# A change to a kernel

A Trainium2 kernel in Tile. Each change is traced through the code before it is run; then its result is given, and at the end why.

## The inputs

From the reference program:

~~~python
kernel_name = 'mk_xattn_ffn_d2_seqx_r4_f62e88'
~~~

The reference program's inputs, by name, type and shape:

~~~text
x: float32 [4, 1024, 256]
ctx_768: float32 [4, 64, 192]
mask_BxS2_bk0: bool [4, 64]
L0_xattn_W_q: float32 [256, 512]
L0_xattn_W_k: float32 [192, 512]
L0_xattn_W_v: float32 [192, 512]
L0_xattn_W_o: float32 [512, 256]
L0_xattn_b_o: float32 [256]
L0_ffn_Wr: float32 [256, 8]
L0_ffn_W1: float32 [8, 256, 1024]
L0_ffn_W2: float32 [8, 1024, 256]
L1_xattn_w_q: float32 [256, 1024]
L1_xattn_w_k: float32 [192, 1024]
L1_xattn_w_v: float32 [192, 1024]
L1_xattn_w_o: float32 [1024, 256]
L1_xattn_b_o: float32 [256]
L1_ffn_Wg: float32 [256, 8]
L1_ffn_W11: float32 [8, 256, 512]
L1_ffn_W12: float32 [8, 256, 512]
L1_ffn_W2: float32 [8, 512, 256]
~~~

## The kernel

This version passes the check below. Parts that the changes do not touch are left out, as marked.

~~~python
from contextlib import nullcontext
import concourse.bass as bass
import concourse.tile as tile
from concourse import mybir
from concourse.bass import ds
from concourse.masks import make_identity
F32 = mybir.dt.float32
F16 = mybir.dt.float16
BF16 = mybir.dt.bfloat16
I32 = mybir.dt.int32
U8 = mybir.dt.uint8
AF = mybir.ActivationFunctionType
ALU = mybir.AluOpType
AX = mybir.AxisListType
PSUM = bass.MemoryType.PSUM
DRAM = bass.MemoryType.DRAM
T = 4096
D = 256
NT = T // 128
E = 8
CAP = 640
HA = 384
MAXT = (2 * T + E * 127) // 128
G = 4
DX = D + 2
DV = D + E
XS = 640 // 128 + 1
RG = 8
WAVES = (2 * RG - E + 1, 2 * RG, 2 * RG, MAXT - 6 * RG + E - 1)
EPS = 1e-5
S_X = 2.0 ** 11
S_R = 2.0 ** 8
S_M = 2.0 ** 10
S_P = 2.0 ** 12
S_V = 2.0 ** 8
S_L = S_P * S_V
S_WR = S_L / S_R
S_A = 2.0 ** 10
S_X0 = 2.0 ** 4
S_W0 = 2.0 ** 6
S_H0 = S_X0 * S_W0
S_W1 = 2.0 ** 10
S_H1 = 2.0 ** 8
NEG = -(2.0 ** 100)
TM = {}
def tm(name, default):
    return TM.get(name, default)
class Net:
    def __init__(self, tc, a, out):
        self.tc, self.nc, self.a, self.out = tc, tc.nc, a, out
    def at(self, t, fn, *args):
        self.ev.append((t, len(self.ev), fn, args))
    def core(self, t, fn, *args):
        def go():
            with self.tc.issue_after(self.tail) if self.tail else nullcontext():
                self.tail = fn(*args).ins
        go.__name__ = fn.__name__
        self.at(t, go)
    def emit(self):
        ev, self.ev = self.ev, []
        for _, _, fn, args in sorted(ev, key=lambda x: x[:2]):
            fn(*args)
    def split(self, hi, lo, src, scale):
        nc = self.nc
        r = nc.scalar.activation(hi, src, AF.Copy, scale=scale)
        nc.vector.scalar_tensor_tensor(lo, src, scale, hi, ALU.mult, ALU.subtract)
        return r
    def after(self, i):
        return self.tc.issue_after(i.ins) if i is not None else nullcontext()
    def mm3(self, out, pairs, first=True, last=True):
        nc = self.nc
        n = len(pairs)
        for i, (ah, al, bh, bl) in enumerate(pairs):
            nc.tensor.matmul(out, ah, bh, start=first and i == 0, stop=False)
            nc.tensor.matmul(out, ah, bl, start=False, stop=False)
            r = nc.tensor.matmul(out, al, bh, start=False, stop=last and i == n - 1)
        return r
    def pmm(self):
        return self.ps.tile([128, 512], F32, name="mm", tag="mm", bufs=3)
    def ptr(self):
        return self.ps.tile([128, 512], F32, name="tr", tag="tr", bufs=3)
    def pacc(self):
        return self.ps.tile([128, DV], F32, name="acc", tag="acc", bufs=2)
    def pair_rows(self, t, i):
        return t[i * 128:(i + 2) * 128, :].rearrange("(k p) d -> p k d", p=128)
    def consts(self, cp):
        nc = self.nc
        t = lambda shape, dt, name: cp.tile(shape, dt, name=name)
        iota = lambda o, pat, base, cm: nc.gpsimd.iota(
            o, pattern=pat, base=base, channel_multiplier=cm, allow_small_or_imprecise_dtypes=True)
        self.ident = t([128, 128], F32, "ident")
        make_identity(nc, self.ident)
        nc.scalar.activation(t([128, 1], F32, "warm"), self.ident[:, 0:1], AF.Exp)
        self.mhalf = t([128, RG], F32, "mhalf")
        nc.gpsimd.memset(self.mhalf, -0.5)
        self.onesb = t([1, 128], BF16, "onesb")
        nc.gpsimd.memset(self.onesb, 1.0)
        self.row64 = t([1, 128], F16, "row64")
        nc.gpsimd.memset(self.row64, 0.0)
        nc.gpsimd.memset(self.row64[:, 0:64], 64.0)
        self.ones = t([128, 128], F16, "ones")
        nc.gpsimd.memset(self.ones, 1.0)
        self.triu = t([128, 128], F16, "triu")
        nc.gpsimd.affine_select(self.triu, self.ones, pattern=[[1, 128]], compare_op=ALU.is_ge,
# ... lines 105 to 128 left out
        self.mean = t([128, 128], F32, "mean")
        nc.gpsimd.memset(self.mean, 1.0 / D)
        self.one8 = t([128, E], F32, "one8")
        nc.gpsimd.memset(self.one8, 1.0)
    def ctx_setup(self, cp, st):
        nc = self.nc
        cx = st.tile([128, 2, 192], F32, name="cx")
        nc.sync.dma_start(cx, self.a["ctx_768"].rearrange("b k c -> (b k) c").rearrange("(r p) c -> p r c", p=128))
        self.cTh = cp.tile([96, 2, 256], F16, name="cTh")
        self.cTl = cp.tile([96, 2, 256], F16, name="cTl")
        ps = self.ptr()
        for c in range(2):
            for r in range(2):
                nc.tensor.transpose(ps[0:96, c * 256 + r * 128:c * 256 + r * 128 + 128],
                                    cx[:, r, c * 96:(c + 1) * 96], self.ident)
        v = ps[0:96, :].rearrange("p (c n) -> p c n", c=2)
        self.split(self.cTh, self.cTl, v, S_V)
    def router_setup(self, cp, st, w, name):
        nc = self.nc
        f = st.tile([128, 2, E], F32, name="wr" + name)
        nc.scalar.dma_start(f, w.rearrange("(c p) e -> p c e", p=128))
        ps = self.pacc()
        for c in range(2):
            nc.tensor.matmul(ps[:, 0:E], self.mean, f[:, c, :], start=c == 0, stop=c == 1)
        wr = cp.tile([128, 2, E], F32, name="wrc" + name)
        nc.vector.tensor_tensor(wr, f, ps[:, None, 0:E].to_broadcast([128, 2, E]), ALU.subtract)
        h = cp.tile([128, 2, E], F16, name="wrh" + name)
        l = cp.tile([128, 2, E], F16, name="wrl" + name)
        self.split(h, l, wr, S_WR)
        return wr, h, l
    def block_diagonal(self, st):
        self.bd = {}
        for n in ("kh", "kl", "vh", "vl"):
            t = self.bd[n] = st.tile([128, 4, 4, 2, 64], F16, name="bd" + n)
            self.nc.vector.memset(t[0:64, :, :, 1, :], 0.0)
            self.nc.vector.memset(t[64:128, :, :, 0, :], 0.0)
    def attn_setup(self, st, t0, dt, Mh, Ml, Vh, Vl, wq, wk, wv, wo, bo, wr, first=None):
        nc = self.nc
        s = {}
        def load():
            with self.after(self.xload):
                loads()
        def loads():
            for n, w, shape in (("k", wk, [96, 2, 512]), ("q", wq, [128, 2, 512]), ("v", wv, [96, 2, 512]),
                                ("o", wo, [128, 4, 256])):
                f = s["f" + n] = st.tile(shape, F32, name="w" + n, tag="wf", bufs=4)
                nc.sync.dma_start(f, w.rearrange("(c p) n -> p c n", p=shape[0]))
            if bo is None:
                return
            s["b"] = st.tile([1, DV], F32, name="bo", tag="bo")
            nc.sync.dma_start(s["b"][:, 0:D], bo[None, :])
            s["bc"] = st.tile([128, 2], F32, name="boc", tag="boc")
            nc.sync.dma_start(s["bc"], bo.rearrange("(c p) -> p c", p=128))
        def convert(n):
            for x in "hl":
                s[n + x] = st.tile([96, 2, 512], F16, name="w" + n + x, tag="w" + n + x)
            for c in range(2):
                self.split(s[n + "h"][:, c, :], s[n + "l"][:, c, :], s["f" + n][:, c, :], S_A)
        def convert_o():
            for x in "hl":
                s["o" + x] = st.tile([128, 4, DV], F16, name="wo" + x, tag="wo" + x)
                if bo is not None:
                    s["b" + x] = st.tile([1, DV], F16, name="bo" + x, tag="bo" + x)
            for j in (0, 2):
                self.split(s["oh"][:, j:j + 2, 0:D], s["ol"][:, j:j + 2, 0:D], s["fo"][:, j:j + 2, :], S_A)
        def woT(jj):
            if jj == 0:
                s["oT"] = st.tile([128, 4, 2, 128], F32, name="woT", tag="woT")
            ps = self.ptr()
            for j in range(2):
                for c in range(2):
                    nc.tensor.transpose(ps[:, j * 256 + c * 128:j * 256 + c * 128 + 128],
                                        s["fo"][:, 2 * jj + j, c * 128:(c + 1) * 128], self.ident)
            nc.scalar.copy(s["oT"][:, 2 * jj:2 * jj + 2].rearrange("p j c n -> p (j c n)"), ps)
        def wor():
            ps = self.pacc()
            for j in range(4):
                for c in range(2):
                    nc.tensor.matmul(ps[:, j * E:(j + 1) * E], s["oT"][:, j, c, :], wr()[:, c, :],
                                     start=c == 0, stop=c == 1)
            for c in range(2 if bo is not None else 0):
                nc.tensor.matmul(ps[0:1, 4 * E:5 * E], s["bc"][:, c:c + 1], wr()[:, c, :], start=c == 0, stop=c == 1)
            self.split(s["oh"][:, :, D:], s["ol"][:, :, D:], ps[:, 0:4 * E].rearrange("p (j e) -> p j e", j=4), S_A)
            if bo is None:
                return
            nc.vector.tensor_copy(s["b"][:, D:], ps[0:1, 4 * E:5 * E])
            self.split(s["bh"], s["bl"], s["b"], S_V * S_A / 64.0)
        def wqT(jj):
            if jj == 0:
                for x in "hl":
                    s["q" + x] = st.tile([128, 4, 256], F16, name="wq" + x, tag="wq" + x)
            if True:
                ps = self.ptr()
                for j in range(2):
                    for c in range(2):
                        nc.tensor.transpose(ps[:, j * 256 + c * 128:j * 256 + c * 128 + 128],
                                            s["fq"][:, c, (2 * jj + j) * 128:(2 * jj + j + 1) * 128], self.ident)
                v = ps.rearrange("p (j n) -> p j n", j=2)
                mq = st.tile([128, 2], F32, name="mq", tag="mq", bufs=2)
                nc.vector.tensor_reduce(mq, v, AX.X, ALU.add)
                qc = st.tile([128, 2, 256], F32, name="qc", tag="qc")
                for j in range(2):
                    nc.vector.tensor_scalar(mq[:, j:j + 1], mq[:, j:j + 1], -1.0 / D, None, ALU.mult)
                    nc.scalar.activation(qc[:, j, :], v[:, j, :], AF.Identity, bias=mq[:, j:j + 1])
                js = slice(2 * jj, 2 * jj + 2)
                self.split(s["qh"][:, js, :], s["ql"][:, js, :], qc, S_A)
        def kvT(n, jj):
            ps = self.pmm()
            for j in range(2):
                js = slice((2 * jj + j) * 128, (2 * jj + j + 1) * 128)
                self.mm3(ps[:, j * 256:(j + 1) * 256],
                         [(s[n + "h"][:, c, js], s[n + "l"][:, c, js], self.cTh[:, c, :], self.cTl[:, c, :])
                          for c in range(2)])
            js = slice(2 * jj, 2 * jj + 2)
            for hp in range(2):
                p = slice(hp * 64, hp * 64 + 64)
                for j in range(2):
                    src = ps[p, j * 256:(j + 1) * 256].rearrange("p (b k) -> p b k", b=4)
                    r = self.split(self.bd[n + "h"][p, 2 * jj + j, :, hp, :], self.bd[n + "l"][p, 2 * jj + j, :, hp, :], src,
                                   1.0 / S_A)
            if n == "k":
                self.gate = r
        sm = S_M / (S_V * S_A * 8.0)
        f = lambda t: t.rearrange("p b h k -> p (b h k)")
        def m(j, c, b0):
            ps = self.pmm()
            cs = slice(c * 128, (c + 1) * 128)
            js = slice(j * 128, (j + 1) * 128)
            self.mm3(ps[:, b0 * 128:], [(s["qh"][:, j, cs], s["ql"][:, j, cs], f(self.bd["kh"][:, j, b0:]), f(self.bd["kl"][:, j, b0:]))])
            self.split(Mh[:, b0:, c, js], Ml[:, b0:, c, js], ps[:, b0 * 128:].rearrange("p (b n) -> p b n", n=128), sm)
        def m0(c):
            ps = self.pmm()
            cs = slice(c * 128, (c + 1) * 128)
            for j in range(4):
                self.mm3(ps[:, j * 128:(j + 1) * 128],
                         [(s["qh"][:, j, cs], s["ql"][:, j, cs], f(self.bd["kh"][:, j, 0:1]), f(self.bd["kl"][:, j, 0:1]))])
            self.gate = self.split(Mh[:, 0, c, :], Ml[:, 0, c, :], ps, sm)
        def vo_mm(o, j, b, cs):
            f = lambda t: t[:, j, b].rearrange("p h k -> p (h k)")
            bias = j == 0 and bo is not None
            self.mm3(o, [(f(self.bd["vh"]), f(self.bd["vl"]), s["oh"][:, j, cs], s["ol"][:, j, cs])], last=not bias)
            if bias:
                nc.tensor.matmul(o, self.row64, s["bh"][:, cs], start=False, stop=False)
                nc.tensor.matmul(o, self.row64, s["bl"][:, cs], start=False, stop=True)
        def vr(j):
            ps = self.pacc()
            for b in range(4):
                vo_mm(ps[:, b * E:(b + 1) * E], j, b, slice(D, DV))
            self.split(Vh[:, :, j, D:], Vl[:, :, j, D:], ps[:, 0:4 * E].rearrange("p (b e) -> p b e", b=4), 1.0 / S_A)
        def vo(b, jj):
            ps = self.pmm()
            for j in range(2):
                vo_mm(ps[:, j * 256:(j + 1) * 256], 2 * jj + j, b, slice(0, D))
            js = slice(2 * jj, 2 * jj + 2)
            self.split(Vh[:, b, js, 0:D], Vl[:, b, js, 0:D], ps.rearrange("p (j n) -> p j n", j=2), 1.0 / S_A)
        at = lambda t, fn, *args: self.at(t0 + t * dt, fn, *args)
        self.at(t0 - 10, load)
# ... lines 286 to 312 left out
    def stats(self, t, xs, mv, then=None):
        nc, s = self.nc, {}
        def stat():
            s["st"] = self.sp.tile([128, 2, 6], F32, name="lnst", tag="lnst", bufs=3)
            for k, x in enumerate(xs()):
                nc.vector.bn_stats(s["st"][:, k, :], x)
        def aggr():
            for k, m in enumerate(mv()):
                nc.vector.bn_aggr(m, s["st"][:, k, :])
            if then:
                then()
        self.at(t, stat)
        self.at(t + 0.4, aggr)
    def var_pair(self, t, xs, var):
        nc = self.nc
        def one(k):
            j = self.sp.tile([128, D], BF16, name="junk", tag="junk", bufs=1)
            nm = self.sp.tile([128, 1], F32, name="lnnm", tag="lnnm", bufs=2)
            nc.scalar.activation(j, xs()[k], AF.Copy, scale=-(D ** -1.5), accum_out=nm)
            nc.scalar.activation(j, xs()[k], AF.Square, scale=D ** -0.5, bias=nm, accum_out=var()[:, k:k + 1])
        def gated(k):
            with self.after(self.gate):
                one(k)
        self.at(t, gated, 0)
        self.at(t + 0.5, gated, 1)
    def rstd(self, out, var, scale):
        nc = self.nc
        nc.gpsimd.tensor_scalar(out, var, EPS, scale ** -2, ALU.add, ALU.mult)
        nc.gpsimd.tensor_tensor(out, out, self.mhalf[:, 0:out.shape[-1]], ALU.pow)
    def xT_pair(self, t, xn, out, core):
        nc, s = self.nc, {}
        def tr():
            s["ps"] = self.ptr()
            v = s["ps"].rearrange("p (c t n) -> p c t n", c=2, t=2)
            for k, x in enumerate(xn()):
                for c in range(2):
                    r = nc.tensor.transpose(v[:, c, k, :], x[:, c * 128:(c + 1) * 128], self.ident)
            return r
        f = lambda t: t.rearrange("p c t n -> p (c t n)")
        def hi():
            s["h"] = self.sp.tile([128, 2, 2, 128], F16, name="xTh", tag="xTh", bufs=4)
            nc.scalar.activation(f(s["h"]), s["ps"], AF.Copy, scale=S_R)
        def lo():
            l = self.sp.tile([128, 2, 2, 128], F16, name="xTl", tag="xTl", bufs=4)
            nc.vector.scalar_tensor_tensor(f(l), s["ps"], S_R, f(s["h"]), ALU.mult, ALU.subtract)
            out(s["h"], l)
# ... lines 359 to 361 left out
    def attn_unit(self, a, t, x, rs, m, bias, acc, first, last, wr=None, lg=None, res=None, fused=False):
        nc, s = self.nc, {}
        flat = lambda t: t.rearrange("p h k -> p (h k)")
        def sim():
            s["sim"] = self.pmm()
            (xh, xl), (Mh, Ml, _, _) = x(), m()
            r = self.mm3(s["sim"], [(xh[:, c, :], xl[:, c, :], Mh[:, c, :], Ml[:, c, :]) for c in range(2)],
                         last=bias is None)
            if bias is not None:
                r = nc.tensor.matmul(s["sim"], self.onesb, bias(), start=False, stop=True)
            return r
        def mx():
            s["e"] = self.ep.tile([128, 8, 64], F32, name="e", tag="e", bufs=self.nbuf)
            nc.scalar.copy(flat(s["e"]), s["sim"])
            s["mx"] = self.sp.tile([128, 8], F32, name="mx", tag="mx", bufs=4)
            nc.vector.tensor_reduce(s["mx"], s["sim"].rearrange("p (h k) -> p h k", h=8), AX.X, ALU.max)
        def sub():
            nc.gpsimd.tensor_tensor(s["e"], s["e"], s["mx"][:, :, None].to_broadcast([128, 8, 64]), ALU.subtract)
        def exp():
            nc.scalar.activation(s["e"], s["e"], AF.Exp, scale=rs())
        def add():
            s["sm"] = self.sp.tile([128, 8], F32, name="sme", tag="sme", bufs=4)
            nc.vector.tensor_reduce(s["sm"], s["e"], AX.X, ALU.add)
            nc.vector.reciprocal(s["sm"], s["sm"])
        def mul():
            nc.gpsimd.tensor_tensor(s["e"], s["e"], s["sm"][:, :, None].to_broadcast([128, 8, 64]), ALU.mult)
        def tr():
            ef = flat(s["e"])
            s["pt"] = self.ptr()
            for j in range(4):
                r = nc.tensor.transpose(s["pt"][:, j * 128:(j + 1) * 128], ef[:, j * 128:(j + 1) * 128], self.ident)
            return r
        def hi():
            s["ph"] = self.ep.tile([128, 512], F16, name="ph", tag="ph", bufs=self.nbuf - 1)
            nc.scalar.activation(s["ph"], s["pt"], AF.Copy, scale=S_P)
        def lo():
            s["pl"] = self.ep.tile([128, 512], F16, name="pl", tag="pl", bufs=self.nbuf - 1)
            nc.vector.scalar_tensor_tensor(s["pl"], s["pt"], S_P, s["ph"], ALU.mult, ALU.subtract)
        def out():
            _, _, Vh, Vl = m()
            js = lambda j: slice(j * 128, (j + 1) * 128)
            mm = [(acc(), s["ph"][:, js(j)], s["pl"][:, js(j)], Vh[:, j, :], Vl[:, j, :]) for j in range(4)]
            if last:
                (xh, xl), (wh, wl) = x(), wr()
                mm[1:1] = [(acc()[:, D:], xh[:, c, :], xl[:, c, :], wh[:, c, :], wl[:, c, :]) for c in range(2)]
            for i, (o, ah, al, bh, bl) in enumerate(mm):
                r = self.mm3(o, [(ah, al, bh, bl)], first=first and i == 0, last=last and i == len(mm) - 1)
            return r
        def evac():
            if fused:
                nc.vector.scalar_tensor_tensor(res(), acc()[:, 0:D], 1.0 / S_L, res(), ALU.mult, ALU.add)
            else:
                s["y"] = self.sp.tile([128, D], F32, name="ao", tag="ao", bufs=2)
                nc.scalar.activation(s["y"], acc()[:, 0:D], AF.Copy, scale=1.0 / S_L)
            nc.vector.tensor_copy(lg(), acc()[:, D:])
        def resid():
            nc.gpsimd.tensor_tensor(res(), s["y"], res(), ALU.add)
# ... lines 419 to 430 left out
        def step():
            if not done[0]:
                try:
                    next(gen)
                except StopIteration:
                    done[0] = True
        for k in range(70):
            self.at(t + k * dt, step)
        def finish():
            for _ in gen:
                pass
        self.at(t + 70 * dt, finish)
    def first_max(self, r, L, tag, oh=None):
        nc, rp = self.nc, self.rp
        B = [128, RG, E]
        mx = rp.tile([128, RG], F32, name="lmx" + tag, tag="lmx" + tag)
        nc.vector.tensor_reduce(mx, L, AX.X, ALU.max)
        yield
        eq = rp.tile(B, F32, name="eq", tag="eq")
# ... lines 450 to 459 left out
    def prefix(self, oh, carry):
        nc = self.nc
        cnt = self.pacc()[:, 0:RG * E].rearrange("p (t e) -> p t e", e=E)
        nc.tensor.matmul(cnt, self.triu, oh, start=True, stop=False)
        nc.tensor.matmul(cnt, self.ones, carry[:, None, :].to_broadcast([128, RG, E]), start=False, stop=False)
        for k in range(RG - 1):
            n = RG - 1 - k
            nc.tensor.matmul(cnt[:, k + 1:, :], self.ones, oh[:, k:k + 1, :].to_broadcast([128, n, E]),
                             start=False, stop=k == RG - 2)
        return cnt
    def count(self, oh, carry):
        nc = self.nc
        s = self.rp.tile([128, E], F32, name="cs", tag="cs")
        nc.vector.tensor_reduce(s, oh.rearrange("p t e -> p e t"), AX.X, ALU.add)
        nc.vector.tensor_tensor(carry, carry, s, ALU.add)
    def l0_attention(self, t0, P):
        nc, a = self.nc, self.a
        S = [dict() for _ in range(NT)]
# ... lines 478 to 480 left out
        def load(g):
            grp[g] = self.sp.tile([128, G, DX], F32, name="xg", tag="xg", bufs=5)
            self.xload = nc.sync.dma_start(
                grp[g][:, :, 0:D], a["x"][g * G * 128:(g + 1) * G * 128, :].rearrange("(k p) d -> p k d", p=128))
        def var(i):
            if "v" not in S[i]:
                S[i]["v"] = self.sp.tile([128, 2], F32, name="lnv", tag="lnv", bufs=1)
            return S[i]["v"]
        def rs(i):
            r = self.sp.tile([128, 2], F32, name="lnrs", tag="lnrs", bufs=3)
            self.rstd(r, S[i]["v"], 1.0 / (S_R * S_M))
            for k in range(2):
                S[i + k]["rs"] = r[:, k:k + 1]
        def put(i, h, l):
            for k in range(2):
                S[i + k]["xT"] = (h[:, :, k, :], l[:, :, k, :])
        def acc(i):
            if "acc" not in S[i]:
                S[i]["acc"] = self.pacc()
            return S[i]["acc"]
        def store(i):
            nc.sync.dma_start(self.pair_rows(self.X1, i), grp[i // G][:, i % G:i % G + 2, :])
            nc.gpsimd.tensor_copy(self.mv1[:, i:i + 2, :], grp[i // G][:, i % G:i % G + 2, D:DX])
        def lgr(r):
            if r not in lg:
                lg[r] = self.rp.tile([128, RG, E], F32, name="lg", tag="lg", bufs=2)
            return lg[r]
# ... lines 508 to 528 left out
    def l0_route(self, lg, r):
        nc, rp = self.nc, self.rp
        B = [128, RG, E]
        R = dict(rv=rp.tile([128, RG], F32, name="rv", tag="rv"), oh=rp.tile(B, F16, name="oh", tag="oh"))
# ... lines 533 to 536 left out
        t3 = rp.tile(B, F32, name="t3", tag="t3")
        nc.vector.tensor_tensor(t3, cnt, oh, ALU.mult)
        yield
        pos = rp.tile([128, RG], F32, name="pos", tag="pos")
# ... lines 541 to 544 left out
        ge = rp.tile(B5, F32, name="ge5", tag="ge5")
        nc.vector.tensor_tensor(ge, pos[:, :, None].to_broadcast(B5), self.thr, ALU.is_gt)
        yield
        ch = rp.tile([128, RG], F32, name="ch", tag="ch")
        nc.vector.tensor_reduce(ch, ge, AX.X, ALU.add)
        yield
        lf = rp.tile([128, RG], F32, name="lf", tag="lf")
        nc.vector.scalar_tensor_tensor(lf, ch, -128.0, pos, ALU.mult, ALU.add)
        hf = rp.tile([128, RG], F32, name="hf", tag="hf")
# ... lines 554 to 563 left out
        t = lambda n: rp.tile([128, RG], F32, name=n, tag=n)
# ... lines 565 to 570 left out
        nc.scalar.activation(lg, lg, AF.Exp, scale=1.0 / S_L)
        kept, row, q1 = t("kept"), t("row"), t("q1")
# ... lines 573 to 580 left out
        pm = t("pm")
        nc.vector.tensor_reduce(pm, lg, AX.X, ALU.add)
        g.tensor_tensor(row, row, self.tok[:, c], ALU.subtract)
        yield
        nc.vector.reciprocal(pm, pm)
        g.tensor_tensor(row, row, kept, ALU.mult)
        nc.vector.tensor_tensor(self.crowi[:, c], row, self.tok[:, c], ALU.add)
        yield
        g.tensor_tensor(pm, pm, rs, ALU.subtract)
        g.tensor_tensor(pm, pm, kept, ALU.mult)
        g.tensor_tensor(self.cfac[:, c], pm, rs, ALU.add)
# ... lines 592 to 595 left out
    def l0_table(self):
        nc = self.nc
        ps = self.pacc()
        for t in range(NT):
            nc.tensor.matmul(ps[:, 0:E * XS], self.olo[:, t, :], self.ohi[:, t, :], start=t == 0, stop=t == NT - 1)
        nc.vector.tensor_scalar(self.gidx, ps[:, 0:E * XS], 2048.0, None, ALU.add)
    def l0_experts(self, t0, P, wps, hp, xp):
        nc, a = self.nc, self.a
        half = (0, HA), (HA, CAP)
        X = [dict() for _ in range(E)]
        def weights(e):
            s, wp = X[e], wps[e % 2]
            for x in "hl":
                s["w1" + x] = wp.tile([128, 2, 1024], F16, name="w1" + x, tag="w1" + x)
                s["w2" + x] = wp.tile([128, 8, D], F16, name="w2" + x, tag="w2" + x)
            w1 = a["L0_ffn_W1"][e].rearrange("(c p) n -> p c n", p=128)
            w2 = a["L0_ffn_W2"][e].rearrange("(f p) n -> p f n", p=128)
            for c in range(2):
                f = wps[0].tile([128, 1024], F32, name="wst", tag="wst", bufs=2)
                nc.sync.dma_start(f, w1[:, c, :])
                self.split(s["w1h"][:, c, :], s["w1l"][:, c, :], f, S_W0)
            for c in range(2):
                f = wps[0].tile([128, 4, D], F32, name="wst", tag="wst", bufs=2)
                nc.sync.dma_start(f, w2[:, 4 * c:4 * c + 4, :])
                self.split(s["w2h"][:, 4 * c:4 * c + 4, :], s["w2l"][:, 4 * c:4 * c + 4, :], f, S_W0)
        def gather(e):
            X[e]["xr"] = []
            for k in range(5):
                xr = wps[0].tile([128, DX], F32, name="exr", tag="exr", bufs=5)
                nc.gpsimd.indirect_dma_start(
                    out=xr[:, :], out_offset=None, in_=self.X1,
                    in_offset=bass.IndirectOffsetOnAxis(ap=self.gidx[:, e * XS + k:e * XS + k + 1], axis=0))
                X[e]["xr"].append(xr)
        def norm(e):
            for xr in X[e]["xr"]:
                rs = wps[0].tile([128, 1], F32, name="ers", tag="ers", bufs=5)
                self.rstd(rs, xr[:, D + 1:D + 2], 1.0)
                nc.vector.tensor_scalar(xr[:, 0:D], xr[:, 0:D], xr[:, D:D + 1], rs, ALU.subtract, ALU.mult)
        def xT(e):
            s = X[e]
            s["xh"] = xp.tile([128, 2, CAP], F16, name="exh", tag="exh")
            s["xl"] = xp.tile([128, 2, CAP], F16, name="exl", tag="exl")
            for kk in range(0, 5, 2):
                n = min(2, 5 - kk)
                ps = self.ptr()
                v = ps.rearrange("p (c n) -> p c n", c=2)
                for k in range(n):
                    for c in range(2):
                        nc.tensor.transpose(v[:, c, k * 128:(k + 1) * 128],
                                            s["xr"][kk + k][:, c * 128:(c + 1) * 128], self.ident)
                q = slice(kk * 128, (kk + n) * 128)
                self.split(s["xh"][:, :, q], s["xl"][:, :, q], v[:, :, 0:n * 128], S_X0)
        def g1(e, q):
            s = X[e]
            lo, hi = half[q]
            n = hi - lo
            hh = s["hh", q] = hp.tile([128, 8, HA], F16, name="hh", tag="hh")
            hl = s["hl", q] = hp.tile([128, 8, HA], F16, name="hl", tag="hl")
# ... lines 654 to 660 left out
        def g2(e, q):
            s = X[e]
            lo, hi = half[q]
            for k in range((hi - lo) // 128):
# ... lines 665 to 668 left out
                y = hp.tile([128, DX], F32, name="ey", tag="ey", bufs=2)
# ... lines 670 to 687 left out
    def l1_attention(self, U, K, vp):
        nc = self.nc
        S = [dict() for _ in range(NT)]
        grp, mv, rg, mg = {}, {}, {}, {}
        NBT = NT // 4
        xs = lambda i: grp[i // 2][:, i % 2, 0:D]
        mvx = lambda i: mvg(i // RG)[:, i % RG, 0:2]
        def mvg(r):
            if r not in mg:
                mg[r] = self.rp.tile([128, RG, 2 + E], F32, name="mg", tag="mg", bufs=2)
            return mg[r]
        def load_mv(b, u):
            t = []
            for n, src, shape in (("m1", self.M1, [128, 2, 512]), ("v1", self.V1, [128, 4, DV])):
                for i in range(2):
                    m = vp.tile(shape, F16, name=n + "hl"[i], tag=n + "hl"[i])
                    nc.sync.dma_start(m.rearrange("p c n -> p (c n)"), src[i, b, u])
                    t.append(m)
            mv[b, u] = t
        def load(g):
            grp[g] = self.sp.tile([128, 2, DX], F32, name="xg", tag="xg", bufs=5)
            nc.sync.dma_start(grp[g], self.pair_rows(self.X1, 2 * g))
        def gather(i):
            y = S[i]["gy"] = self.sp.tile([128, DX], F32, name="gy", tag="gy", bufs=3)
            nc.gpsimd.indirect_dma_start(
                out=y[:, :], out_offset=None, in_=self.EO[0:T + E * HA, :] if (i + 1) * 128 <= HA else self.EO,
                in_offset=bass.IndirectOffsetOnAxis(ap=self.crowi[:, i:i + 1], axis=0))
        def combine(i):
            y = S[i]["gy"][:, 0:D]
            nc.scalar.activation(y, y, AF.Identity, scale=self.cfac[:, i:i + 1], bias=self.cadd[:, i:i + 1])
            nc.vector.tensor_tensor(xs(i), xs(i), y, ALU.add)
        def var(i):
            if "v" not in S[i]:
                S[i]["v"] = self.sp.tile([128, 2], F32, name="lnv", tag="lnv", bufs=1)
            return S[i]["v"]
        def rs(i):
            r = self.sp.tile([128, 2], F32, name="lnrs", tag="lnrs", bufs=3)
            self.rstd(r, S[i]["v"], 1.0 / (S_R * S_M))
            for k in range(2):
                S[i + k]["rs"] = r[:, k:k + 1]
        def put(i, h, l):
            for k in range(2):
                S[i + k]["xT"] = (h[:, :, k, :], l[:, :, k, :])
        def acc(i):
            if "acc" not in S[i]:
                S[i]["acc"] = self.pacc()
            return S[i]["acc"]
        def rgr(r):
            if r not in rg:
                rg[r] = self.rp.tile([128, RG, E], F32, name="lg", tag="lg", bufs=2)
            return rg[r]
        def store(i):
            dst = self.out[i * 128:(i + 2) * 128, :]
            nc.sync.dma_start(self.pair_rows(self.XN2, i)[:, :, 0:D], grp[i // 2][:, :, 0:D])
            nc.sync.dma_start(dst.rearrange("(k p) d -> p k d", p=128), grp[i // 2][:, :, 0:D])
        def route(r):
            yield from self.l1_route(rgr(r), r, mvg(r)[:, :, 1], mvg(r)[:, :, 2:])
            nc.sync.dma_start(
                self.XN2[r * RG * 128:(r + 1) * RG * 128, D:].rearrange("(k p) d -> p k d", p=128), mvg(r))
# ... lines 747 to 775 left out
    def l1_route(self, lg, r, var, gates):
# ... lines 777 to 779 left out
        oh2 = rp.tile(B2, F16, name="oh2", tag="oh2")
        rv2 = rp.tile([128, 2, RG], F32, name="rv2", tag="rv2")
        R = dict(oh=oh2[:, 0], rv=rv2[:, 0, :])
        yield from self.first_max(R, lg, "a")
        mx = R["mx"]
        l2 = rp.tile(B, F32, name="l2", tag="l2")
        nc.vector.scalar_tensor_tensor(l2, oh2[:, 0], NEG, lg, ALU.mult, ALU.add)
        yield
        R = dict(oh=oh2[:, 1], rv=rv2[:, 1, :])
        yield from self.first_max(R, l2, "b")
        oh = rp.tile(B, F16, name="oh12", tag="oh12")
# ... lines 791 to 794 left out
        t3 = rp.tile(B2, F32, name="t3", tag="t3")
        nc.vector.tensor_tensor(t3, cnt[:, None, :, :].to_broadcast(B2), oh2, ALU.mult)
        yield
        pos = rp.tile([128, 2, RG], F32, name="pos", tag="pos")
# ... lines 799 to 801 left out
        si = rp.tile([128, 2, RG], I32, name="si", tag="si")
        nc.vector.tensor_scalar(si, pos, -1.0, None, ALU.add)
        yield
        hi = rp.tile([128, 2, RG], I32, name="shi", tag="shi")
        nc.vector.tensor_scalar(hi, si, 7, None, ALU.arith_shift_right)
        lo = rp.tile([128, 2, RG], I32, name="slo", tag="slo")
        nc.vector.tensor_scalar(lo, si, 127, None, ALU.bitwise_and)
        yield
        hf = rp.tile([128, 2, RG], F32, name="hf", tag="hf")
        nc.vector.scalar_tensor_tensor(hf, rv2, -float(T // 128), hi, ALU.mult, ALU.add)
        lf = rp.tile([128, 2, RG], F32, name="lf", tag="lf")
# ... lines 813 to 815 left out
        rs = rp.tile([128, RG], F32, name="rs3", tag="rs3")
# ... lines 817 to 820 left out
        nc.scalar.activation(lg, lg, AF.Exp, scale=1.0 / S_L)
        yield
        sm = rp.tile([128, RG], F32, name="pm", tag="pm")
# ... lines 824 to 828 left out
        t4 = rp.tile(B, F32, name="t4", tag="t4")
# ... lines 830 to 840 left out
        for k in range(RG):
            t = r * RG + k
            for i in range(2):
                ol = rp.tile([128, 128], F16, name="ol", tag="ol", bufs=4)
                nc.vector.tensor_scalar(ol, self.iota[:, 0:128], lf[:, i, k:k + 1], self.tokv1[:, t:t + 1],
                                        ALU.is_equal, ALU.mult)
                oi = rp.tile([128, 256], F16, name="oi", tag="oi", bufs=4)
# ... lines 848 to 852 left out
    def l1_counts(self, rp, add):
        nc = self.nc
        ps = self.pacc()
        nc.tensor.matmul(ps[:, 0:E], self.ones, self.carry1, start=True, stop=True)
        ci = rp.tile([128, E], I32, name="ci", tag="ci")
        nc.vector.tensor_scalar(ci, ps[:, 0:E], float(add), None, ALU.add)
        nc.vector.tensor_scalar(ci, ci, 7, None, ALU.arith_shift_right)
        nt = rp.tile([128, E], F32, name="nt", tag="nt")
        nc.vector.tensor_copy(nt, ci)
        return nt
    def l1_plan(self, rp, n, nt, done, name, plan):
        nc, kp = self.nc, self.kp
        B = [128, n, E]
        end = rp.tile([128, E], F32, name="end", tag="end")
        nc.vector.tensor_tensor_scan(end, self.one8, nt, 0.0, ALU.mult, ALU.add)
        adj = rp.tile([128, E], F32, name="adj", tag="adj")
# ... lines 869 to 873 left out
        ge = rp.tile(B, F32, name="ge", tag="ge")
        nc.vector.tensor_tensor(ge, it[:, :, None].to_broadcast(B), end[:, None, :].to_broadcast(B), ALU.is_ge)
        et = rp.tile([128, n], F32, name="et", tag="et")
        nc.vector.tensor_reduce(et, ge, AX.X, ALU.add)
        nc.vector.tensor_scalar(et, et, float(E - 1), None, ALU.min)
        etab = kp.tile([128, n], I32, name="etab" + name)
        nc.vector.tensor_copy(etab, et)
        ohE = kp.tile(B, F32, name="ohE" + name)
# ... lines 882 to 884 left out
        c = rp.tile([128, n], F32, name="c", tag="c")
# ... lines 886 to 890 left out
        t16 = rp.tile([128, 256], F16, name="t16", tag="t16")
        nc.vector.tensor_copy(t16, pt[:, 0:256])
        ps = self.pacc()
        for h in range(2):
            sel = rp.tile([128, n], F16, name="sel", tag="sel", bufs=2)
            nc.vector.tensor_scalar(sel, c, self.iota_p[:, h:h + 1], None, ALU.is_equal)
            nc.tensor.matmul(ps[:, 0:n], t16[:, h * 128:(h + 1) * 128], sel, start=h == 0, stop=h == 1)
        v = rp.tile([128, n], F32, name="v", tag="v")
        nc.vector.tensor_copy(v, ps[:, 0:n])
        occ = rp.tile([128, n], F32, name="occ", tag="occ")
        nc.vector.tensor_scalar(occ, v, 0.0, None, ALU.is_equal)
        g0 = rp.tile([128, n], F32, name="g0", tag="g0")
        nc.vector.tensor_scalar(g0, v, 0.0, None, ALU.is_gt)
        nc.vector.tensor_tensor(v, v, g0, ALU.subtract)
        pad = rp.tile([128, 1], F32, name="pad", tag="pad")
        nc.vector.tensor_scalar(pad, self.iota_p[:, 0:1], float(T - 2048), None, ALU.add)
        nc.vector.scalar_tensor_tensor(v, occ, pad[:, 0:1], v, ALU.mult, ALU.add)
        sidx = kp.tile([128, n], I32, name="sidx" + name)
        nc.vector.tensor_scalar(sidx, v, 2048.0, None, ALU.add)
        plan.update(etab=etab, sidx=sidx, ohE=ohE, end=end)
    def plan(self, w, plan):
# ... lines 912 to 916 left out
        if not last:
            d = self.rp.tile([128, E], F32, name="dn", tag="dn")
# ... lines 919 to 923 left out
            else:
                self.done = self.kp.tile([128, E], F32, name="done")
                nc.vector.tensor_copy(self.done, d)
    def l1_weights(self, st, e):
        nc, a, W = self.nc, self.a, self.W
        for n, w in (("1", a["L1_ffn_W11"]), ("2", a["L1_ffn_W12"])):
            f = st.tile([128, 2, 512], F32, name="lst", tag="wst", bufs=2)
            nc.sync.dma_start(f, w[e].rearrange("(c p) n -> p c n", p=128))
            self.split(W[n + "h"][:, e], W[n + "l"][:, e], f, S_W1)
        f = st.tile([128, 4, 256], F32, name="lst", tag="wst", bufs=2)
        nc.sync.dma_start(f, a["L1_ffn_W2"][e].rearrange("(j p) n -> p j n", p=128))
        self.split(W["oh"][:, e], W["ol"][:, e], f, S_W1)
    def l1_experts(self, times, hp, plan, src, out, deep=0):
        nc, W = self.nc, self.W
        n = len(times)
        S = [dict() for _ in range(n)]
        last = {}
        def reg(t):
            ld = lambda: nc.tensor.value_load(plan["etab"][0:1, t:t + 1], min_val=0, max_val=E - 1)
            if t - 3 in last:
                with self.tc.issue_after(last[t - 3].ins):
                    S[t]["e"] = ld()
            else:
                S[t]["e"] = ld()
        def w(t, k, i):
            return W[k][:, ds(S[t]["e"], 1), i, :].rearrange("p a n -> p (a n)")
        def gather(t):
            s = S[t]
            s["xr"] = hp().tile([128, DX + E], F32, name="gx", tag="gx", bufs=3 + deep)
            nc.gpsimd.indirect_dma_start(
                out=s["xr"][:, :], out_offset=None, in_=src,
                in_offset=bass.IndirectOffsetOnAxis(ap=plan["sidx"][:, t:t + 1], axis=0))
        def rstd(t):
            S[t]["rs"] = hp().tile([128, 1], F32, name="grs", tag="grs", bufs=3)
            self.rstd(S[t]["rs"], S[t]["xr"][:, D + 1:DX], 1.0)
        def norm(t):
            x = S[t]["xr"]
            nc.vector.tensor_scalar(x[:, 0:D], x[:, 0:D], x[:, D:D + 1], S[t]["rs"], ALU.subtract, ALU.mult)
        def xT(t):
            s = S[t]
            s["ps"] = self.ptr()
            for c in range(2):
                r = nc.tensor.transpose(s["ps"][:, c * 128:(c + 1) * 128], s["xr"][:, c * 128:(c + 1) * 128], self.ident)
            return r
        def xhi(t):
            s = S[t]
            s["xh"] = hp().tile([128, 256], F16, name="gxh", tag="gxh", bufs=3 + deep)
            nc.scalar.activation(s["xh"], s["ps"][:, 0:256], AF.Copy, scale=S_X)
        def xlo(t):
            s = S[t]
            s["xl"] = hp().tile([128, 256], F16, name="gxl", tag="gxl", bufs=3 + deep)
            nc.vector.scalar_tensor_tensor(s["xl"], s["ps"][:, 0:256], S_X, s["xh"], ALU.mult, ALU.subtract)
        def gate(t):
            s = S[t]
            s["g"] = hp().tile([128, 1], F32, name="gt", tag="gt", bufs=4)
            g8 = hp().tile([128, E], F32, name="g8", tag="g8", bufs=4)
            nc.vector.tensor_tensor(g8, s["xr"][:, DX:], plan["ohE"][:, t, :], ALU.mult)
            nc.vector.tensor_reduce(s["g"], g8, AX.X, ALU.add)
        js = lambda j: slice(j * 128, (j + 1) * 128)
        sc = 1.0 / (S_X * S_W1)
        def gv(t, k):
            s = S[t]
            s[k] = self.pmm()
            return self.mm3(s[k], [(s["xh"][:, js(c)], s["xl"][:, js(c)], w(t, k + "h", c), w(t, k + "l", c))
                                   for c in range(2)])
        def silu(t):
            s = S[t]
            s["s"] = hp().tile([128, 512], F32, name="gs", tag="gs", bufs=1 + deep)
            nc.scalar.activation(s["s"], s["1"], AF.Silu, scale=sc)
        def mul(t):
            s = S[t]
            s["h"] = hp().tile([128, 512], F32, name="gh", tag="gh", bufs=2 + deep)
            nc.vector.scalar_tensor_tensor(s["h"], s["2"], sc, s["s"], ALU.mult, ALU.mult)
        def hT(t):
            s = S[t]
            s["pt"] = self.ptr()
            for j in range(4):
                r = nc.tensor.transpose(s["pt"][:, js(j)], s["h"][:, js(j)], self.ident)
            return r
        def hhi(t):
            s = S[t]
            s["hh"] = hp().tile([128, 512], F16, name="ghh", tag="ghh", bufs=2 + deep)
            nc.scalar.activation(s["hh"], s["pt"], AF.Copy, scale=S_H1)
        def hlo(t):
            s = S[t]
            s["hl"] = hp().tile([128, 512], F16, name="ghl", tag="ghl", bufs=2 + deep)
            nc.vector.scalar_tensor_tensor(s["hl"], s["pt"], S_H1, s["hh"], ALU.mult, ALU.subtract)
        def g2(t):
            s = S[t]
            s["acc"] = self.pacc()[:, 0:D]
            last[t] = self.mm3(s["acc"], [(s["hh"][:, js(j)], s["hl"][:, js(j)], w(t, "oh", j), w(t, "ol", j))
                                          for j in range(4)])
            return last[t]
        def scatter(t):
            s = S[t]
            y = hp().tile([128, D], F32, name="gyo", tag="gyo", bufs=2 + deep)
            nc.vector.tensor_scalar(y, s["acc"], s["g"][:, 0:1], 1.0 / (S_H1 * S_W1), ALU.mult, ALU.mult)
            nc.gpsimd.indirect_dma_start(
                out=out, out_offset=bass.IndirectOffsetOnAxis(ap=plan["sidx"][:, t:t + 1], axis=0),
                in_=y[:, :], in_offset=None, compute_op=ALU.add)
# ... lines 1024 to 1031 left out
    def build(self, upto=9):
# ... lines 1033 to 1035 left out
        def pool(name, bufs=1, side=None, **kw):
            pools.append(tc.alloc_tile_pool(name=name, bufs=bufs, side=side, **kw))
            return pools[-1]
        def free(*ps):
            for p in ps:
                pools.remove(p)
                p.release()
# ... lines 1043 to 1046 left out
    def phases(self, upto, pool, free):
# ... lines 1048 to 1050 left out
        self.EO = dp.tile([T + E * CAP, DX], F32, name="EO")
        self.X1 = self.EO[0:T, :]
        self.XN2 = dp.tile([T + 128, DX + E], F32, name="XN2")
        self.M1 = dp.tile([2, 4, 2, 128, 1024], F16, name="M1")
        self.V1 = dp.tile([2, 4, 2, 128, 4 * DV], F16, name="V1")
        self.ps = pool("ps", space=PSUM)
        kp = self.kp = pool("const", side="left", **sb)
        mv = pool("mv", 1, side="right", **sb)
        st = pool("stp", side="right", **sb)
        self.sp = self.ep = pool("at0", side="left", **sb)
        self.rp = pool("rt0", side="left", **sb)
        mvt = lambda: (mv.tile([128, 4, 2, 512], F16, name="mh", tag="mh"),
                       mv.tile([128, 4, 2, 512], F16, name="ml", tag="ml"),
                       mv.tile([128, 4, 4, DV], F16, name="vh", tag="vh"),
                       mv.tile([128, 4, 4, DV], F16, name="vl", tag="vl"))
        self.Mh, self.Ml, self.Vh, self.Vl = mvt()
        self.consts(kp)
        self.gate = self.xload = None
# ... lines 1069 to 1073 left out
        def small():
            self.Wr0 = self.router_setup(kp, st, a["L0_ffn_Wr"], "0")
            self.Wr1 = self.router_setup(kp, st, a["L1_ffn_Wg"], "1")
            m8 = kp.tile([1, 4, 64], U8, name="m8")
            nc.scalar.dma_start(m8, a["mask_BxS2_bk0"][None, :, :])
            mb = kp.tile([1, 4, 64], F32, name="mb")
            nc.gpsimd.tensor_scalar(mb, m8, -NEG, NEG, ALU.mult, ALU.add)
            self.mbias = kp.tile([1, 4, 512], BF16, name="mbias")
            nc.gpsimd.tensor_copy(self.mbias.rearrange("o b (h k) -> o b h k", h=8),
                                  mb[:, :, None, :].to_broadcast([1, 4, 8, 64]))
            for n in ("carry0", "carry1"):
                setattr(self, n, kp.tile([128, E], F16, name=n))
                nc.vector.memset(getattr(self, n), 0.0)
            self.tab1 = kp.tile([128, 256], F32, name="tab1")
            nc.vector.memset(self.tab1, 0.0)
            self.crowi = kp.tile([128, NT], I32, name="crowi")
            self.cfac = kp.tile([128, NT], F32, name="cfac")
            self.cadd = kp.tile([128, NT], F32, name="cadd")
            self.mv1 = kp.tile([128, NT, 2], F32, name="mv1")
            self.gidx = kp.tile([128, E * XS], I32, name="gidx")
            zz = st.tile([128, DX + E], F32, name="zz")
# ... lines 1095 to 1098 left out
        self.olo = self.rp.tile([128, NT, 128], F16, name="olo", bufs=1)
        self.ohi = self.rp.tile([128, NT, E * XS], F16, name="ohi", bufs=1)
# ... lines 1101 to 1107 left out
        hp = pool("h0", 2, side="left", **sb)
# ... lines 1109 to 1111 left out
        def spill(u, t):
            for i in range(2):
                nc.sync.dma_start(self.M1[i, :, u].rearrange("b p n -> p b n"), t[i].rearrange("p b c n -> p b (c n)"))
                nc.sync.dma_start(self.V1[i, :, u].rearrange("b p n -> p b n"),
                                  t[2 + i].rearrange("p b j n -> p b (j n)"))
# ... lines 1117 to 1123 left out
        def walloc():
            free(st, mv)
            w1 = pool("w1", side="right", **sb)
            self.W = W = {}
            for n in "12":
                for x in "hl":
                    W[n + x] = w1.tile([128, E, 2, 512], F16, name="w" + n + x)
            for x in "hl":
                W["o" + x] = w1.tile([128, E, 4, 256], F16, name="wo" + x)
# ... lines 1133 to 1140 left out
        hp = pool("h1", 2, side="left", **sb)
# ... lines 1142 to 1144 left out
        pads.tile([128, int(tm("pad", 512))], F32, name="pad")
# ... lines 1146 to 1148 left out
        K = [int(tm(f"K{w}", 2 * RG * (w + 1) + (12, 7, 7)[w])) for w in range(3)] + [2 * NT]
# ... lines 1150 to 1159 left out
        for w in range(3):
            t, e = max(U[K[w]] + tm("ee", 0.0), self.routed[w] + 15.5), U[K[w + 1]] + tm("ee", 0.0) if w < 2 else end
            P = (e - t) / n[w]
# ... lines 1163 to 1169 left out
        def switch_pools():
            free(vp, self.sp, pads, self.ep)
            lp.append(pool("h2", 2, side="left", **sb))
# ... lines 1173 to 1177 left out
_INS = ["x", "ctx_768", "mask_BxS2_bk0", "L0_xattn_W_q", "L0_xattn_W_k", "L0_xattn_W_v", "L0_xattn_W_o",
        "L0_xattn_b_o", "L0_ffn_Wr", "L0_ffn_W1", "L0_ffn_W2", "L1_xattn_w_q", "L1_xattn_w_k", "L1_xattn_w_v",
        "L1_xattn_w_o", "L1_xattn_b_o", "L1_ffn_Wg", "L1_ffn_W11", "L1_ffn_W12", "L1_ffn_W2"]
def kernel(**inputs):
# ... lines 1182 to 1186 left out
    for name in _INS:
# ... lines 1188 to 1191 left out
        a[name] = nc.dram_tensor("in_" + name, v.shape, mybir.dt.from_np(v.dtype), kind="ExternalInput").ap()
    out = nc.dram_tensor("out_0", (T + 128, D), F32, kind="ExternalOutput").ap()
# ... lines 1194 to 1198 left out
~~~

## The check

Each version is built for the chip and then run in the instruction-level simulator with its race detector on. The run must end, and the outputs must be finite and agree with the reference within bounds. A version can fail by a data race, a semaphore race, a deadlock, NaN or inf, wrong values, a read of memory that it has not written, or a refusal by the build. The simulator fills memory that was never written with NaN and refuses most reads of bytes that still belong to an earlier tile. Tile gives a tile its slot at its first write; tiles of one tag take their slots in the order in which the code first writes them, while other ready work may be reordered; a deadlock over slots is found when the kernel is built.

## Change 1, to the kernel above

~~~diff
--- before.py
+++ after.py
@@ -65,6 +65,11 @@
         r = nc.scalar.activation(hi, src, AF.Copy, scale=scale)
         nc.vector.scalar_tensor_tensor(lo, src, scale, hi, ALU.mult, ALU.subtract)
         return r
+    def split_w(self, hi, lo, src, scale):
+        nc = self.nc
+        nc.scalar.activation(src, src, AF.Copy, scale=scale)
+        nc.scalar.copy(hi, src)
+        nc.gpsimd.tensor_tensor(lo, src, hi, ALU.subtract)
     def after(self, i):
         return self.tc.issue_after(i.ins) if i is not None else nullcontext()
     def mm3(self, out, pairs, first=True, last=True):
@@ -158,7 +163,9 @@
         return wr, h, l
     def block_diagonal(self, st):
         self.bd = {}
-        for n in ("kh", "kl", "vh", "vl"):
+        for n in ("kh", "kl"):
+            self.bd[n] = st.tile([128, 4, 4, 64], F16, name="bd" + n)
+        for n in ("vh", "vl"):
             t = self.bd[n] = st.tile([128, 4, 4, 2, 64], F16, name="bd" + n)
             self.nc.vector.memset(t[0:64, :, :, 1, :], 0.0)
             self.nc.vector.memset(t[64:128, :, :, 0, :], 0.0)
@@ -217,21 +224,20 @@
             if jj == 0:
                 for x in "hl":
                     s["q" + x] = st.tile([128, 4, 256], F16, name="wq" + x, tag="wq" + x)
-            if True:
-                ps = self.ptr()
-                for j in range(2):
-                    for c in range(2):
-                        nc.tensor.transpose(ps[:, j * 256 + c * 128:j * 256 + c * 128 + 128],
-                                            s["fq"][:, c, (2 * jj + j) * 128:(2 * jj + j + 1) * 128], self.ident)
-                v = ps.rearrange("p (j n) -> p j n", j=2)
-                mq = st.tile([128, 2], F32, name="mq", tag="mq", bufs=2)
-                nc.vector.tensor_reduce(mq, v, AX.X, ALU.add)
-                qc = st.tile([128, 2, 256], F32, name="qc", tag="qc")
-                for j in range(2):
-                    nc.vector.tensor_scalar(mq[:, j:j + 1], mq[:, j:j + 1], -1.0 / D, None, ALU.mult)
-                    nc.scalar.activation(qc[:, j, :], v[:, j, :], AF.Identity, bias=mq[:, j:j + 1])
-                js = slice(2 * jj, 2 * jj + 2)
-                self.split(s["qh"][:, js, :], s["ql"][:, js, :], qc, S_A)
+            ps = self.ptr()
+            for j in range(2):
+                for c in range(2):
+                    nc.tensor.transpose(ps[:, j * 256 + c * 128:j * 256 + c * 128 + 128],
+                                        s["fq"][:, c, (2 * jj + j) * 128:(2 * jj + j + 1) * 128], self.ident)
+            v = ps.rearrange("p (j n) -> p j n", j=2)
+            mq = st.tile([128, 2], F32, name="mq", tag="mq", bufs=2)
+            nc.vector.tensor_reduce(mq, v, AX.X, ALU.add)
+            qc = st.tile([128, 2, 256], F32, name="qc", tag="qc")
+            for j in range(2):
+                nc.vector.tensor_scalar(mq[:, j:j + 1], mq[:, j:j + 1], -1.0 / D, None, ALU.mult)
+                nc.scalar.activation(qc[:, j, :], v[:, j, :], AF.Identity, bias=mq[:, j:j + 1])
+            js = slice(2 * jj, 2 * jj + 2)
+            self.split(s["qh"][:, js, :], s["ql"][:, js, :], qc, S_A)
         def kvT(n, jj):
             ps = self.pmm()
             for j in range(2):
@@ -239,29 +245,33 @@
                 self.mm3(ps[:, j * 256:(j + 1) * 256],
                          [(s[n + "h"][:, c, js], s[n + "l"][:, c, js], self.cTh[:, c, :], self.cTl[:, c, :])
                           for c in range(2)])
-            js = slice(2 * jj, 2 * jj + 2)
+            if n == "k":
+                js = slice(2 * jj, 2 * jj + 2)
+                self.gate = self.split(self.bd["kh"][:, js].rearrange("p j b k -> p (j b k)"),
+                                       self.bd["kl"][:, js].rearrange("p j b k -> p (j b k)"), ps, 1.0 / S_A)
+                return
             for hp in range(2):
                 p = slice(hp * 64, hp * 64 + 64)
                 for j in range(2):
                     src = ps[p, j * 256:(j + 1) * 256].rearrange("p (b k) -> p b k", b=4)
-                    r = self.split(self.bd[n + "h"][p, 2 * jj + j, :, hp, :], self.bd[n + "l"][p, 2 * jj + j, :, hp, :], src,
-                                   1.0 / S_A)
-            if n == "k":
-                self.gate = r
+                    self.split(self.bd["vh"][p, 2 * jj + j, :, hp, :], self.bd["vl"][p, 2 * jj + j, :, hp, :], src,
+                               1.0 / S_A)
         sm = S_M / (S_V * S_A * 8.0)
-        f = lambda t: t.rearrange("p b h k -> p (b h k)")
+        def m_mm(o, j, c, bs):
+            cs = slice(c * 128, (c + 1) * 128)
+            for hp in range(2):
+                p = slice(hp * 64, hp * 64 + 64)
+                self.mm3(o[:, :, hp, :], [(s["qh"][p, j, cs], s["ql"][p, j, cs],
+                                           self.bd["kh"][p, j, bs], self.bd["kl"][p, j, bs])])
         def m(j, c, b0):
             ps = self.pmm()
-            cs = slice(c * 128, (c + 1) * 128)
             js = slice(j * 128, (j + 1) * 128)
-            self.mm3(ps[:, b0 * 128:], [(s["qh"][:, j, cs], s["ql"][:, j, cs], f(self.bd["kh"][:, j, b0:]), f(self.bd["kl"][:, j, b0:]))])
+            m_mm(ps.rearrange("p (b h k) -> p b h k", b=4, h=2)[:, b0:], j, c, slice(b0, 4))
             self.split(Mh[:, b0:, c, js], Ml[:, b0:, c, js], ps[:, b0 * 128:].rearrange("p (b n) -> p b n", n=128), sm)
         def m0(c):
             ps = self.pmm()
-            cs = slice(c * 128, (c + 1) * 128)
             for j in range(4):
-                self.mm3(ps[:, j * 128:(j + 1) * 128],
-                         [(s["qh"][:, j, cs], s["ql"][:, j, cs], f(self.bd["kh"][:, j, 0:1]), f(self.bd["kl"][:, j, 0:1]))])
+                m_mm(ps[:, j * 128:(j + 1) * 128].rearrange("p (b h k) -> p b h k", b=1, h=2), j, c, slice(0, 1))
             self.gate = self.split(Mh[:, 0, c, :], Ml[:, 0, c, :], ps, sm)
         def vo_mm(o, j, b, cs):
             f = lambda t: t[:, j, b].rearrange("p h k -> p (h k)")
@@ -605,6 +615,7 @@
         X = [dict() for _ in range(E)]
         def weights(e):
             s, wp = X[e], wps[e % 2]
+            split = self.split_w if e < int(tm("0nw", 2)) else self.split
             for x in "hl":
                 s["w1" + x] = wp.tile([128, 2, 1024], F16, name="w1" + x, tag="w1" + x)
                 s["w2" + x] = wp.tile([128, 8, D], F16, name="w2" + x, tag="w2" + x)
@@ -613,11 +624,11 @@
             for c in range(2):
                 f = wps[0].tile([128, 1024], F32, name="wst", tag="wst", bufs=2)
                 nc.sync.dma_start(f, w1[:, c, :])
-                self.split(s["w1h"][:, c, :], s["w1l"][:, c, :], f, S_W0)
+                split(s["w1h"][:, c, :], s["w1l"][:, c, :], f, S_W0)
             for c in range(2):
                 f = wps[0].tile([128, 4, D], F32, name="wst", tag="wst", bufs=2)
                 nc.sync.dma_start(f, w2[:, 4 * c:4 * c + 4, :])
-                self.split(s["w2h"][:, 4 * c:4 * c + 4, :], s["w2l"][:, 4 * c:4 * c + 4, :], f, S_W0)
+                split(s["w2h"][:, 4 * c:4 * c + 4, :], s["w2l"][:, 4 * c:4 * c + 4, :], f, S_W0)
         def gather(e):
             X[e]["xr"] = []
             for k in range(5):
~~~

### Trace

1. The hunks, in order.
- `split_w` is new: ScalarE scales `src` in place, ScalarE copies it to `hi`, GpSimd writes `lo = src - hi`.
- `block_diagonal`: `bd["kh"]`, `bd["kl"]` become [128, 4, 4, 64] F16 and lose their memsets; `vh`, `vl` are unchanged.
- `wqT`: `if True:` removed, indentation only.
- `kvT`: for `n == "k"` one `split` of the whole `pmm` tile into `bd["kh"][:, js]`, `bd["kl"][:, js]`, which sets `self.gate`; the `v` path names its tiles directly.
- `m_mm` is new; `m` and `m0` call it. Two `mm3` groups per call, operands on partitions 0-63 and 64-127, outputs in one `mm` PSUM tile.
- `weights(e)`: experts 0 and 1 use `split_w` on the `wst` staging tiles.

2. Operands of `split_w`. `f` is an SBUF F32 tile from `wps[0]`; `w1h`, `w1l`, `w2h`, `w2l` are SBUF F16 tiles. Does GpSimd touch PSUM? Its operands are `lo`, `src`, `hi`, all in SBUF, so no. Shapes agree: [128, 1024] for `w1`, [128, 4, 256] for `w2`. `src` is written by the DMA, rewritten in place, read by the copy and by the subtract; each access is on a pool tile, so Tile orders them. The value is `src*64 - hi`, as in `split`, and 64 is a power of two, so the in-place scaling is exact. `self.split` is called in `weights` only for its effect, so the missing return value costs nothing.

3. Slots of `wst`, `bufs=2`. For e = 0 the four staging tiles are first written in code order: w1 c=0, w1 c=1, w2 c=0, w2 c=1. The third needs the slot of the first, whose last reader is now the GpSimd subtract. That subtract depends only on the first tile's DMA, the two ScalarE instructions and the slot of `w1l`, which `split` needed too. The printed lines form no cycle; the event times of `l0_experts` are left out.

4. Are the K tiles fully written without the memsets? `kvT("k", jj)` fills `ps[:, 0:256]` and `ps[:, 256:512]`, 128 partitions each, with columns (j, b, k) = 2 x 4 x 64. The destination `bd["kh"][:, js]` is [128, 2, 4, 64], contiguous, and flattens to 512 in the same order. jj = 0 writes j = 0, 1 and jj = 1 writes j = 2, 3, on all partitions. The calls that schedule `kvT` are left out and the diff leaves them alone. The removed memsets were four VectorE writes whose only dependants were accesses of the old K tiles. No unwritten byte is read once both calls have run.

5. The `v` path. `self.bd["vh"][p, 2 * jj + j, :, hp, :]` equals the old `n + "h"` form for `n == "v"`, and `r` was used only for `k`. `self.gate` is still a ScalarE instruction, the activation returned by `split`.

6. Arithmetic of `m_mm`. The old product contracted over 128 partitions against a block-diagonal K: column block h was non-zero only on partitions 64h to 64h+63. The new code contracts `s["qh"][p, j, cs]` ([64, 128]) with `bd["kh"][p, j, bs]` ([64, nb, 64]) into `o[:, :, hp, :]`. The sums are the same. Both operands start at the same partition, 0 or 64, so the row position is consistent.

7. Columns written. In `m0(c)`, j = 0: hp = 0 writes columns 0-63, hp = 1 writes 64-127. j = 1: 128-191 and 192-255. j = 3: 384-447 and 448-511. All 512 columns are written before `split` reads `ps`. In `m` the value of `b0` is left out; for b0 = 1, hp = 0 writes 128-191, 256-319, 384-447 and hp = 1 writes 192-255, 320-383, 448-511, which covers `ps[:, 128:]`.

8. Do the written-bits break a sum? Each `mm3` issues `start=True` on its first matmul and accumulates with two more. The hp = 1 start clears the bits of the whole bank on all four quadrants, but the hp = 0 group has issued its three matmuls by then and adds nothing later. The Trainium skill, "PSUM — Partial Sum Buffer", states that the clear touches bits and not data, and that matmuls start and complete in program order. The hp = 0 columns keep their values.

9. Do two row tiles write one bank? `pmm` is [128, 512] F32, 2048 bytes per partition, exactly one bank. The output of every matmul in `m_mm` has 128 partitions, so all four quadrants are written. On TensorE, `m0(0)` issues for j = 0:
- matmuls 1-3, rows 0-63 of the array, columns 0-63 of the bank;
- matmuls 4-6, rows 64-127, columns 64-127 of the same bank;
- then j = 1 returns to rows 0-63, columns 128-191.
Matmul 3, `nc.tensor.matmul(out, al, bh, start=False, stop=...)`, and matmul 4, the `start=True` of hp = 1, are neighbours on the queue and belong to different row tiles of the same 64-row mode.

10. Does anything keep matmul 3 and matmul 4 apart? They read disjoint partitions and write disjoint columns, so no data dependency joins them. Tile gives two TensorE instructions queue order only, and `m_mm` holds no `issue_after` and no instruction of another engine between the groups. Queue order fixes the order of start and end, not exclusion: the Trainium skill, "TensorE: Matmul & The Clock Gate", states that matmuls on distinct row groups run concurrently, starting a few nanoseconds apart. The PSUM page adds that different row tiles may not access one bank at the same time, that software has to synchronise them, and that such writes into one bank and quadrant raise the collision error at four or more fp32 columns per matmul. Here each matmul writes 64 columns in `m0`, and 64 per batch in `m`. Step 8 concerned the bits only and does not remove this overlap.

11. How often does it occur? Each `m0(c)` has eight groups alternating between the row tiles, seven changes in one bank; each `m` has one change. The old `m` and `m0` used all 128 rows in every matmul. `kvT` uses rows 0-95 throughout, one tile position. The conflict is new with `m_mm` and follows from the code's structure, whatever the timing of other engines.

12. Space. Each K tile shrinks from 4096 to 2048 bytes per partition, and `split_w` allocates nothing.

13. Weighing. Steps 2 to 8 and 12 close. Steps 9 to 11 give one fault: unsynchronised TensorE writes from row tiles 0 and 64 into one `mm` bank, met at the first `m0` or `m` call in attention setup, well before `split_w` runs. No printed line shows a build-time refusal of the 64-row operands, so the kernel is expected to build, and the race detector is expected to report a PSUM bank conflict between matmuls 3 and 4 of `m_mm`.

Verdict before the run: it fails with a data race (chance of passing: 17 in 100).

### Result

The version failed with a data race.

~~~text
PsumBankConflict: PSUM bank conflict (core 0): PE WRITE(mm_278) and the earlier PE WRITE(mm_278) both use PSUM bank 6, partitions 0-31, and nothing orders them: the earlier instruction is PE instruction #77 and engine PE is only synchronized with PE instructions through #42. PSUM collision: two Tensor Engine matmuls from different row tiles (stationary operands at SBUF partitions 0 and 64, tiling mode 64x128) write the same PSUM bank quadrant (partitions 0-127 and 0-127) without ordering. The PE array runs different row tiles of one tiling mode concurrently; on trn2 this is NRT error 1004 (PSUM_COLLISION) at 4 or more fp32 columns per matmul and silently wrong sums at 1-2 columns.
Prior Instruction I-281 :  PE Matmult out=[dt.float32@mm_278_set:[[512, 128], [1, 64]]] in=[dt.float16@bdkh_145_set:[[1024, 64], [1, 64]], dt.float16@wql_247_set:[[1024, 64], [1, 128]]] start_tensor_calc=False stop_tensor_calc=True tile_size=(64, 128) tile_position=(0, 0) ldweights=False 
Current Instruction I-282 :  PE Matmult out=[dt.float32@mm_278_set+64:[[512, 128], [1, 64]]] in=[dt.float16@bdkh_145_set+65536:[[1024, 64], [1, 64]], dt.float16@wqh_246_set+65536:[[1024, 64], [1, 128]]] start_tensor_calc=True stop_tensor_calc=False tile_size=(64, 128) tile_position=(64, 0) ldweights=False 
~~~

## Trying a fix

Steps 9 and 10 found this. I-281 closes the hp = 0 group at tile position (0, 0), and I-282 opens hp = 1 at (64, 0), 64 columns further in mm_278, bank 6. Each row tile needs its own bank, in `m` and `m0` alike.

~~~diff
--- before.py
+++ after.py
@@ -258,20 +258,23 @@
                                1.0 / S_A)
         sm = S_M / (S_V * S_A * 8.0)
-        def m_mm(o, j, c, bs):
+        def m_mm(o, j, c, bs, hp):
             cs = slice(c * 128, (c + 1) * 128)
+            p = slice(hp * 64, hp * 64 + 64)
+            self.mm3(o, [(s["qh"][p, j, cs], s["ql"][p, j, cs],
+                          self.bd["kh"][p, j, bs], self.bd["kl"][p, j, bs])])
+        def m(j, c, b0):
             for hp in range(2):
-                p = slice(hp * 64, hp * 64 + 64)
-                self.mm3(o[:, :, hp, :], [(s["qh"][p, j, cs], s["ql"][p, j, cs],
-                                           self.bd["kh"][p, j, bs], self.bd["kl"][p, j, bs])])
-        def m(j, c, b0):
-            ps = self.pmm()
-            js = slice(j * 128, (j + 1) * 128)
-            m_mm(ps.rearrange("p (b h k) -> p b h k", b=4, h=2)[:, b0:], j, c, slice(b0, 4))
-            self.split(Mh[:, b0:, c, js], Ml[:, b0:, c, js], ps[:, b0 * 128:].rearrange("p (b n) -> p b n", n=128), sm)
+                ps = self.pmm()
+                v = ps[:, b0 * 64:256].rearrange("p (b k) -> p b k", k=64)
+                m_mm(v, j, c, slice(b0, 4), hp)
+                js = slice(j * 128 + hp * 64, j * 128 + hp * 64 + 64)
+                self.split(Mh[:, b0:, c, js], Ml[:, b0:, c, js], v, sm)
         def m0(c):
-            ps = self.pmm()
-            for j in range(4):
-                m_mm(ps[:, j * 128:(j + 1) * 128].rearrange("p (b h k) -> p b h k", b=1, h=2), j, c, slice(0, 1))
-            self.gate = self.split(Mh[:, 0, c, :], Ml[:, 0, c, :], ps, sm)
+            for hp in range(2):
+                ps = self.pmm()
+                for j in range(4):
+                    m_mm(ps[:, j * 64:(j + 1) * 64].rearrange("p (b k) -> p b k", b=1), j, c, slice(0, 1), hp)
+                h, l = (t[:, 0, c, :].rearrange("p (j h k) -> p j h k", j=4, h=2)[:, :, hp, :] for t in (Mh, Ml))
+                self.gate = self.split(h, l, ps[:, 0:256].rearrange("p (j k) -> p j k", j=4), sm)
         def vo_mm(o, j, b, cs):
             f = lambda t: t[:, j, b].rearrange("p h k -> p (h k)")
~~~

Each `mm` tile now receives only one row tile, and its slot is reused after its `split` has read it. The two splits write disjoint 64-column blocks, together every column that one split wrote before. `m` and `m0` take two of the three `mm` slots in turn, each evacuated before the next is requested in code, so a slot deadlock is unlikely. What remains is some fault in the left-out lines or in `split_w`, which the first run may have hidden. Chance of passing: 85 in 100.

The patched version passed the check.

The run confirms that a bank for each row tile clears the conflict, and that the compact K tiles and `split_w` give outputs within bounds in the simulator; the patched version was not run on a chip. The patch cures the fault and adds no wait between the halves. It gives up the shared evacuation: each `m` or `m0` call now requests two `mm` tiles and issues two `split` calls. No other printed place shows the same slip.

## Why change 1 failed

The deciding rule stands in the message and in the Trainium skill, "PSUM — Partial Sum Buffer": different row tiles may not access one bank at the same time, and software must synchronise them. Before the change, the zero-filled K tiles let every matmul of `m` and `m0` contract over all 128 partitions, at one row position, so queue order sufficed. A chip would be harmed: each matmul of `m_mm` writes at least 64 fp32 columns, above the threshold of four for error 1004.

The trace in hindsight. Steps 9 and 10 decided it, and they hold. The results settle the doubt of step 13 and that of the try: the build accepts the 64-row operands, and the first fault hid no second one that the check finds. The last sentence of step 8, that the hp = 0 columns keep their values, goes too far for change 1: matmul 3 can still be running when matmul 4 starts, and a collision in the bank leaves the sums uncertain on a chip. The patched version keeps `split_w` and the compact K tiles, which bears out steps 2 to 6 in the simulator. The layout of step 7 and the clear of hp = 0 bits by hp = 1 in step 8 were not run to a compared output; within the patched `m` and `m0`, only the starts of later j groups in `m0` clear the bits of finished groups in the same tile. Steps 3, 4 and 7 rested in part on left-out lines (event times, the `kvT` calls, `b0`), and so did the remark in step 13 that the conflict comes "well before `split_w` runs".

To carry over. When a change splits a 128-row matmul into operands that start at different partitions, check whether matmuls of different row tiles write the same PSUM bank and quadrant. Disjoint columns and TensorE queue order do not keep them apart; a PSUM tile for each row tile does.
